# A change to a kernel

A Trainium2 kernel in Tile for eight cores. Each change is traced through the code before it is run; then its result is given, and at the end why.

## The inputs

From the reference program:

~~~python
kernel_name = 'mk_seq_preln_d1_jaxref_r4_07a966'
~~~

The reference program's inputs, by name, type and shape, before any split over the cores:

~~~text
L0_attn_x: bfloat16 [4, 512, 512]
L0_attn_Wq: bfloat16 [512, 512]
L0_attn_bq: bfloat16 [512]
L0_attn_Bq: bfloat16 [16, 512]
L0_attn_Aq: bfloat16 [512, 16]
L0_attn_Wk: bfloat16 [512, 512]
L0_attn_bk: bfloat16 [512]
L0_attn_Bk: bfloat16 [16, 512]
L0_attn_Ak: bfloat16 [512, 16]
L0_attn_Wv: bfloat16 [512, 512]
L0_attn_bv: bfloat16 [512]
L0_attn_Bv: bfloat16 [16, 512]
L0_attn_Av: bfloat16 [512, 16]
L0_attn_Wo: bfloat16 [512, 512]
L0_attn_bo: bfloat16 [512]
L0_attn_Bo: bfloat16 [16, 512]
L0_attn_Ao: bfloat16 [512, 16]
L0_ffn_w_gate: bfloat16 [512, 2048]
L0_ffn_w_up: bfloat16 [512, 2048]
L0_ffn_w_down: bfloat16 [2048, 512]
~~~

## The kernel

This version passes the check below.

~~~python
from concourse import mybir
import concourse.bass as bass
from concourse.libnrt import PhysicalAddress, get_dma_mask_from_physical
from concourse.replica_groups import logical_to_physical_core_id
from concourse.masks import make_identity
BF = mybir.dt.bfloat16
F32 = mybir.dt.float32
ALU = mybir.AluOpType
ACTF = mybir.ActivationFunctionType
AX = mybir.AxisListType
Pool = mybir.EngineType.Pool
def input_shard_spec():
    s = {"L0_attn_x": (("core_a", "core_b"), None, None)}
    for n in "qkv":
        s["L0_attn_W" + n] = ("hbm", None)
        s["L0_attn_A" + n] = ("hbm", None)
        s["L0_attn_b" + n] = ("hbm",)
    return s
def _peer(arm, r):
    base = arm.logical - arm.logical % 8
    phys = logical_to_physical_core_id(base + r, arm.node_id_4)
    pa = PhysicalAddress.from_phys(phys, node_id=arm.node_id_4)
    return pa, get_dma_mask_from_physical(arm.pa.phys, phys)
def kernel(tc, ins, outs):
    nc = tc.nc
    out = outs[0]
    g = lambda n: ins["L0_attn_" + n]
    PE, DVE, ACT, GP, SP = nc.tensor, nc.vector, nc.scalar, nc.gpsimd, nc.sync
    SCALE = 32 ** -0.5
    U32 = mybir.dt.uint32
    U16 = mybir.dt.uint16
    with tc.sbuf_pool(name="c", bufs=1) as cp, tc.sbuf_pool(name="w", bufs=2) as wp, tc.psum_pool(name="ps", bufs=1) as pp:
        T = lambda shape, name, dt=BF: cp.tile(shape, dt, name=name)
        psA = lambda shape, name, dt=F32: pp.tile(shape, dt, name=name, tag="A", bufs=2)
        psS = lambda shape, name, dt=F32: pp.tile(shape, dt, name=name, tag="S", bufs=2)
        psV = lambda shape, name, dt=F32: pp.tile(shape, dt, name=name, tag="V", bufs=2)
        wn = T([128, 3, 2, 512], "wn")
        xnat = T([128, 4, 512], "xnat")
        bnat = T([96, 512], "bnat")
        bon = T([16, 512], "bon")
        boT = T([128, 4, 16], "boT")
        anat = T([128, 3, 2, 16], "anat")
        bcol = T([128, 3, 2, 1], "bcol")
        won = T([128, 4, 512], "won")
        aon = T([128, 4, 16], "aon")
        aoT = T([33, 512], "aoT")
        rcv = T([128, 2, 256], "rcv")
        every = T([128, 8, 2, 512], "every")
        ident = T([128, 128], "ident")
        ones = T([128, 512], "ones")
        neg1 = T([128, 128], "neg1")
        ax = T([128, 3, 2, 128], "ax")
        stt = T([128, 4, 32], "stt")
        toT = T([33, 256], "toT")
        mcs = [T([128, 128], "mc%d" % i) for i in range(3)]
        zero = lambda eng, ap: eng.memset(ap.bitcast(U32), 0)
        DVE.memset(ones[:], 1.0)
        zero(DVE, bnat[:])
        make_identity(nc, ident[:])
        GP.memset(neg1[:], -1.0)
        half = T([128, 4, 2], "half", F32)
        GP.memset(half[:, :, 0:1], -0.5)
        GP.memset(half[:, :, 1:2], 0.5)
        epst = T([128, 1], "epst", F32)
        GP.memset(epst[:], 1e-5)
        zero(GP, ax[:])
        zero(GP, stt[:])
        for m in mcs:
            zero(GP, m[:])
        zero(GP, rcv[:])
        zero(GP, every[:])
        zero(GP, aoT[0:32, :])
        zero(GP, toT[0:32, :])
        GP.memset(toT[32:33, :], 1.0)
        pid = SP.partition_id()
        h = pid % 2
        ACT.dma_start(out=wn[:, 0], in_=g("Wq")[:, :].rearrange("(t p) d -> p t d", p=128))
        xr = g("x")[0]
        SP.dma_start(out=xnat[:, 0:2], in_=xr[bass.ds((1 - h) * 256, 256), :].rearrange("(t p) d -> p t d", p=128))
        SP.dma_start(out=xnat[:, 2:4], in_=xr[bass.ds(h * 256, 256), :].rearrange("(t p) d -> p t d", p=128))
        for i, n in enumerate("qkv"):
            SP.dma_start(out=bnat[(0, 16, 64)[i]:(0, 16, 64)[i] + 16, :], in_=g("B" + n)[:, :])
        SP.dma_start(out=wn[:, 1], in_=g("Wk")[:, :].rearrange("(t p) d -> p t d", p=128))
        for i, n in enumerate("qkv"):
            SP.dma_start(out=anat[:, i], in_=g("A" + n)[:, :].rearrange("(t p) r -> p t r", p=128))
        SP.dma_start(out=wn[:, 2], in_=g("Wv")[:, :].rearrange("(t p) d -> p t d", p=128))
        for i, n in enumerate("qkv"):
            SP.dma_start(out=bcol[:, i], in_=g("b" + n)[:].rearrange("(t p o) -> p t o", p=128, o=1))
        SP.dma_start(out=bon[:, 0:256], in_=g("Bo")[:, bass.ds(h * 256, 256)])
        SP.dma_start(out=bon[:, 256:512], in_=g("Bo")[:, bass.ds((1 - h) * 256, 256)])
        wov = g("Wo")
        SP.dma_start(out=won[:, :, 0:256], in_=wov[:, bass.ds(h * 256, 256)].rearrange("(t p) d -> p t d", p=128))
        SP.dma_start(out=won[:, :, 256:512], in_=wov[:, bass.ds((1 - h) * 256, 256)].rearrange("(t p) d -> p t d", p=128))
        SP.dma_start(out=aon[:], in_=g("Ao")[:, :].rearrange("(t p) r -> p t r", p=128))
        SP.dma_start(out=aoT[32:33, :], in_=g("bo")[:].rearrange("(o d) -> o d", o=1))
        wg = T([128, 4, 2048], "wg")
        wu = T([128, 4, 2048], "wu")
        wd = T([128, 4, 4, 512], "wd")
        wgv = ins["L0_ffn_w_gate"][:, :].rearrange("(t p) i -> p t i", p=128)
        wuv = ins["L0_ffn_w_up"][:, :].rearrange("(t p) i -> p t i", p=128)
        wdv = ins["L0_ffn_w_down"][:, :].rearrange("(b p a) d -> p b a d", p=128, a=4)
        for c in range(2):
            SP.dma_start(out=wg[:, :, c * 1024:(c + 1) * 1024], in_=wgv[:, :, c * 1024:(c + 1) * 1024])
            SP.dma_start(out=wu[:, :, c * 1024:(c + 1) * 1024], in_=wuv[:, :, c * 1024:(c + 1) * 1024])
            SP.dma_start(out=wd[:, 2 * c:2 * c + 2], in_=wdv[:, 2 * c:2 * c + 2])
        ACT.preload_act_table_set("natural_log_exp_and_others")
        with tc.collective(replica_groups=[list(range(8))], shared_outs=[every[:], rcv[:]], sems=3) as cc, tc.manual_schedule(engines={mybir.EngineType.PE, mybir.EngineType.Activation, mybir.EngineType.DVE}):
            p = psV([128, 512], "warm")
            for i in range(6):
                PE.matmul(p[:], ones[:, 0:128], ones[:], start=True, stop=True)
            wT = T([128, 4, 768], "wT")
            def wtr(i, eng):
                p = (psV if i == 2 else psS)([128, 4, 256], "wtp", BF)
                for ot in range(2):
                    for dt in range(4):
                        PE.transpose(p[:, dt, ot * 128:ot * 128 + 128], wn[:, i, ot, dt * 128:dt * 128 + 128], ident[:])
                eng(wT[:, :, i * 256:(i + 1) * 256], p[:])
            xT = T([128, 4, 512], "xT")
            st6 = T([128, 4, 6], "st6", F32)
            mv = T([128, 4, 2], "mv", F32)
            wtr(0, ACT.copy)
            def xtr(c):
                xp = psA([128, 4, 256], "xtp", BF)
                for t in (2 * c, 2 * c + 1):
                    for dt in range(4):
                        PE.transpose(xp[:, dt, (t % 2) * 128:(t % 2) * 128 + 128], xnat[:, t, dt * 128:dt * 128 + 128], ident[:])
                    DVE.bn_stats(st6[:, t], xnat[:, t])
                for t in (2 * c, 2 * c + 1):
                    DVE.bn_aggr(mv[:, t], st6[:, t])
                ACT.copy(xT[:, :, c * 256:c * 256 + 256], xp[:])
            xtr(0)
            bT = T([128, 4, 96], "bT")
            p = psV([128, 4, 96], "btp", BF)
            for dt in range(4):
                PE.transpose(p[:, dt], bnat[:, dt * 128:dt * 128 + 128], ident[0:96, 0:96])
            ACT.copy(bT[:], p[:])
            xtr(1)
            wtr(1, DVE.tensor_copy)
            rs = T([128, 4, 2], "rs", F32)
            lnv = T([128, 4, 1], "lnv", F32)
            rhl = T([128, 4, 2], "rhl")
            ACT.activation(lnv[:], mv[:, :, 1:2], ACTF.Ln, bias=epst[:])
            rstd, std = rs[:, :, 0:1], rs[:, :, 1:2]
            ACT.activation(rstd, lnv[:], ACTF.Exp, scale=-0.5)
            ACT.activation(std, lnv[:], ACTF.Exp, scale=0.5)
            wtr(2, ACT.copy)
            DVE.tensor_copy(stt[:, :, 0:2], mv[:, :, 0:1].to_broadcast([128, 4, 2]))
            DVE.tensor_tensor(stt[:, :, 2:4], mv[:, :, 0:1].to_broadcast([128, 4, 2]), stt[:, :, 0:2], ALU.subtract)
            DVE.tensor_copy(rhl[:, :, 0:1], rstd)
            DVE.tensor_tensor(rhl[:, :, 1:2], rstd, rhl[:, :, 0:1], ALU.subtract)
            DVE.tensor_copy(stt[:, :, 4:5], std)
            DVE.tensor_tensor(stt[:, :, 5:6], std, stt[:, :, 4:5], ALU.subtract)
            lt = T([128, 512], "lt")
            lp = psA([128, 512], "ltp")
            qT = T([128, 2, 512], "qT")
            kT = T([128, 2, 512], "kT")
            v = T([128, 4, 256], "v")
            axT = T([128, 768], "axT")
            pj = {}
            def pmain(hg, i, ps):
                p = pj[hg, i] = ps([128, 512], "qkp")
                c0 = i * 256 + hg * 128
                def mm(dt):
                    PE.matmul(p[:], wT[:, dt, c0:c0 + 128], xT[:, dt], start=(dt == 0), stop=False)
                return [lambda dt=dt: mm(dt) for dt in range(4)]
            def pfin(hg, i):
                p = pj[hg, i]
                c0 = i * 256 + hg * 128
                PE.matmul(p[:], axT[:, c0:c0 + 128], lt[:], start=False, stop=True)
                DVE.tensor_tensor((qT, kT)[i][:, hg], p[:], rbc[:], ALU.mult)
            def vproj(t):
                p = psV([128, 256], "vp")
                for dt in range(4):
                    PE.matmul(p[:], xT[:, dt, t * 128:t * 128 + 128], wT[:, dt, 512:768], start=(dt == 0), stop=False)
                PE.matmul(p[:], lt[:, t * 128:t * 128 + 128], axT[:, 512:768], start=False, stop=True)
                ACT.activation(v[:, t], p[:], ACTF.Copy, scale=rs[:, t, 0:1])
            bw = psV([128, 112], "bw")
            def wsums(p, c, i):
                for ot in range(2):
                    for dt in range(4):
                        c0 = i * 256 + ot * 128
                        PE.matmul(p[:, c + ot:c + ot + 1], wT[:, dt, c0:c0 + 128], ones[:, 0:1], start=(dt == 0), stop=(dt == 3))
            wsums(bw, 96, 0)
            for dt in range(4):
                PE.matmul(bw[:, 0:96], ones[:, 0:128], bT[:, dt], start=(dt == 0), stop=(dt == 3))
            for dt in range(2):
                PE.matmul(lp[0:96, :], bT[:, dt], xT[:, dt], start=(dt == 0), stop=False)
            wsums(bw, 98, 1)
            for dt in range(2, 4):
                PE.matmul(lp[0:96, :], bT[:, dt], xT[:, dt], start=False, stop=(dt == 3))
            wsums(bw, 100, 2)
            for t in range(4):
                PE.matmul(lp[96:128, t * 128:t * 128 + 128], stt[:, t], ident[:], start=True, stop=True, tile_position=(0, 96))
            ACT.copy(lt[:], lp[:])
            p = psV([128, 512], "rbp")
            for t in range(4):
                for e in range(2):
                    PE.matmul(p[:, t * 128:t * 128 + 128], rhl[:, t, e:e + 1].to_broadcast([128, 128]), ident[:], start=(e == 0), stop=(e == 1))
            rbc = T([128, 512], "rbc", F32)
            ACT.copy(rbc[:], p[:])
            for f in pmain(0, 0, psS):
                f()
            ab = T([128, 3, 2, 16], "ab", F32)
            abs_ = T([128, 3, 2], "abs_", F32)
            wsn = T([128, 3, 2, 1], "wsn", F32)
            DVE.tensor_tensor(ab[:, 0:2], anat[:, 0:2], bw[:, 0:32].rearrange("p (w o r) -> p w o r", w=2, o=1).to_broadcast([128, 2, 2, 16]), ALU.mult)
            DVE.tensor_tensor(ab[:, 2:3], anat[:, 2:3], bw[:, 64:80].rearrange("p (w o r) -> p w o r", w=1, o=1).to_broadcast([128, 1, 2, 16]), ALU.mult)
            DVE.tensor_reduce(abs_[:], ab[:], AX.X, ALU.add)
            for w, r in ((0, 0), (1, 16), (0, 32), (1, 48), (2, 64)):
                GP.tensor_scalar(ax[:, w, :, r:r + 16], anat[:, w], 0.5, 0.0, ALU.mult, ALU.add)
            GP.tensor_copy(ax[:, :, :, 100:102], bcol[:].to_broadcast([128, 3, 2, 2]))
            def axstep(n, w0, w1, wsp):
                w = slice(w0, w1)
                if n == 0:
                    DVE.scalar_tensor_tensor(wsn[:, w, :, 0], abs_[:, w], -0.5, wsp.rearrange("p (w o) -> p w o", o=2), ALU.mult, ALU.subtract)
                elif n == 1:
                    DVE.tensor_copy(ax[:, w, :, 96:97], wsn[:, w])
                elif n == 2:
                    DVE.tensor_tensor(ax[:, w, :, 97:98], wsn[:, w], ax[:, w, :, 96:97], ALU.subtract)
                elif n == 3:
                    DVE.tensor_copy(ax[:, w, :, 98:100], ax[:, w, :, 96:98])
                else:
                    p = psV([128, (w1 - w0) * 256], "axp", BF)
                    for i in range(w0, w1):
                        for ot in range(2):
                            c0 = (i - w0) * 256 + ot * 128
                            PE.transpose(p[:, c0:c0 + 128], ax[:, i, ot], ident[:])
                    ACT.copy(axT[:, w0 * 256:w1 * 256], p[:])
            for n in range(5):
                axstep(n, 0, 3, bw[:, 96:102])
            DVE.tensor_tensor(lt[32:64, :], lp[0:32, :], lt[0:32, :], ALU.subtract)
            for f in pmain(0, 1, psS):
                f()
            pfin(0, 0)
            pfin(0, 1)
            snd = T([128, 2, 256], "snd")
            own = T([128, 2, 256], "own")
            UN = [(0, 0), (1, 0), (0, 1), (1, 1), (2, 0), (2, 1), (3, 0), (3, 1)]
            st = {}
            def S(u, j):
                qt, hg = UN[u]
                s = psS([128, 512], "s")
                r = slice(32 * j, 32 * j + 32)
                PE.matmul(s[:], qT[r, hg, qt * 128:qt * 128 + 128], kT[r, hg, :], start=True, stop=True)
                DVE.tensor_reduce(mcs[u % 3][:, 32 * j:32 * j + 1], s[:], AX.X, ALU.max)
            def mx(u, nf):
                mf = psV([128, 512], "mf")
                for i in range(nf):
                    PE.matmul(mf[:, 128:512], ones[:, 0:128], ones[:, 0:384], start=True, stop=True)
                mp = mf[:, 0:64].bitcast(BF)
                PE.transpose(mp, mcs[u % 3][:], ident[:])
                st[u, "m"] = wp.tile([128, 1, 128], BF, name="mT", bufs=3)
                ACT.copy(st[u, "m"][:, 0], mp)
            def fill(n):
                mf = psV([128, 512], "mf")
                for i in range(n):
                    PE.matmul(mf[:, 128:512], ones[:, 0:128], ones[:, 0:384], start=True, stop=True)
            def ST(u, pr, extra):
                qt, hg = UN[u]
                a = psA([128, 2, 4, 128], "a")
                m = st[u, "m"]
                for e in range(2):
                    j = 2 * pr + e
                    PE.matmul(a[:, e], neg1[32 * j:32 * j + 1, :], m[32 * j:32 * j + 1].to_broadcast([1, 4, 128]), start=True, stop=False, skip_group_check=True)
                if extra:
                    extra.pop(0)()
                if len(extra) == 2:
                    extra.pop(0)()
                for kt in range(4):
                    for e in range(2):
                        j = 2 * pr + e
                        r = slice(32 * j, 32 * j + 32)
                        PE.matmul(a[:, e, kt], kT[r, hg, kt * 128:kt * 128 + 128], qT[r, hg, qt * 128:qt * 128 + 128], start=False, stop=(kt == 3), skip_group_check=True)
                    if kt == 1 and extra:
                        extra.pop(0)()
                while extra:
                    extra.pop(0)()
                P = wp.tile([128, 2, 4, 128], BF, name="P", bufs=4)
                st[u, pr] = P
                ACT.activation(P[:], a[:], ACTF.Exp, scale=SCALE)
            def PV(u):
                qt, hg = UN[u]
                ov = psV([128, 2, 128], "ov")
                for kt in range(4):
                    for j in range(4):
                        r = slice(32 * j, 32 * j + 32)
                        c0 = hg * 128 + 32 * j
                        PE.matmul(ov[r, 0], v[:, kt, c0:c0 + 32], st[u, j // 2][:, j % 2, kt], start=(kt == 0), stop=(kt == 3), tile_position=(0, 32 * j), skip_group_check=True)
                    for j in range(4):
                        r = slice(32 * j, 32 * j + 32)
                        PE.matmul(ov[r, 1], ones[:, 0:32], st[u, j // 2][:, j % 2, kt], start=False, stop=(kt == 3), tile_position=(0, 32 * j), skip_group_check=True)
                ls = wp.tile([128, 128], F32, name="ls")
                rc = wp.tile([128, 128], F32, name="rc")
                ACT.activation(ls[:], ov[:, 1], ACTF.Ln)
                ACT.activation(rc[:], ls[:], ACTF.Exp, scale=-1.0)
                st[u, "o"] = ov, rc
            def PVmul(u):
                qt, hg = UN[u]
                ov, rc = st[u, "o"]
                dst = (snd, own)[qt // 2]
                DVE.tensor_tensor(dst[:, hg, (qt % 2) * 128:(qt % 2) * 128 + 128], ov[:, 0], rc[:], ALU.mult)
            woT = T([128, 4, 512], "woT")
            def wotr(c):
                p = psV([128, 2, 512], "wop", BF)
                for dd in range(2):
                    for ot in range(4):
                        dt = 2 * c + dd
                        PE.transpose(p[:, dd, ot * 128:ot * 128 + 128], won[:, ot, dt * 128:dt * 128 + 128], ident[:])
                ACT.copy(woT[:, 2 * c:2 * c + 2], p[:])
            def aotr():
                p = psV([16, 512], "aop", BF)
                for ot in range(4):
                    PE.transpose(p[:, ot * 128:ot * 128 + 128], aon[:, ot], ident[:])
                ACT.activation(aoT[0:16, :], p[:], ACTF.Copy, scale=0.5)
                p = psV([128, 4, 16], "bop", BF)
                for dt in range(4):
                    PE.transpose(p[:, dt], bon[:, dt * 128:dt * 128 + 128], ident[0:16, 0:16])
                ACT.copy(boT[:], p[:])
            src = lambda dt: own[:, dt] if dt < 2 else rcv[:, dt - 2]
            x1 = T([128, 2, 512], "x1", F32)
            xn2 = T([128, 2, 512], "xn2")
            x2T = T([128, 4, 256], "x2T")
            s2 = T([128, 2, 6], "s2", F32)
            mv2 = T([128, 2, 2], "mv2", F32)
            r2 = T([128, 2, 1], "r2", F32)
            def oproj(t):
                tk = slice(t * 128, t * 128 + 128)
                p = psV([16, 128], "top")
                for dt in range(4):
                    PE.matmul(p[:], boT[:, dt], src(dt)[:, tk], start=(dt == 0), stop=(dt == 3))
                ACT.copy(toT[0:16, tk], p[:])
                p = psS([128, 512], "op")
                for dt in range(4):
                    PE.matmul(p[:], src(dt)[:, tk], woT[:, dt], start=(dt == 0), stop=False)
                PE.matmul(p[:], toT[:, tk], aoT[:], start=False, stop=True)
                DVE.tensor_tensor(x1[:, t], p[:], xnat[:, 2 + t], ALU.add)
                DVE.bn_stats(s2[:, t], x1[:, t])
                DVE.bn_aggr(mv2[:, t], s2[:, t])
                GP.tensor_scalar(r2[:, t], mv2[:, t, 1:2], 1e-5, 0.0, ALU.add, ALU.add)
                GP.tensor_tensor(r2[:, t], r2[:, t], half[:, 0, 0:1], ALU.pow)
                DVE.tensor_scalar(xn2[:, t], x1[:, t], mv2[:, t, 0:1], r2[:, t], ALU.subtract, ALU.mult)
            def x2tr(t):
                tk = slice(t * 128, t * 128 + 128)
                p = psV([128, 4, 128], "x2p", BF)
                for dt in range(4):
                    PE.transpose(p[:, dt], xn2[:, t, dt * 128:dt * 128 + 128], ident[:])
                DVE.tensor_copy(x2T[:, :, tk], p[:])
            hs = T([128, 2, 4, 4, 128], "hs")
            pdl = {}
            def gu(t, b):
                tk = slice(t * 128, t * 128 + 128)
                pd = psA([128, 2, 4, 128], "pd")
                for i, w in enumerate((wg, wu)):
                    for a in range(4):
                        for dt in range(4):
                            PE.matmul(pd[:, i, a], w[:, dt, b * 512 + a:b * 512 + 512:4], x2T[:, dt, tk], start=(dt == 0), stop=(dt == 3))
                pdl[t, b] = pd
            def gv(t, b):
                pd = pdl[t, b]
                W = lambda n, k: wp.tile([128, k, 128], BF, name=n)
                sg, hh, ha, mk, hi, lo, th = W("sg", 4), W("hh", 4), W("ha", 4), W("mk", 4), W("hi", 2), W("lo", 2), W("th", 2)
                ACT.activation(sg[:], pd[:, 0], ACTF.Silu)
                if (t, b) == (1, 3):
                    sel()
                DVE.tensor_tensor(hh[:], sg[:], pd[:, 1], ALU.mult)
                if (t, b) == (1, 3):
                    DVE.tensor_scalar(ha[:].bitcast(U16), hh[:].bitcast(U16), 0x7FFF, None, ALU.bitwise_and)
                else:
                    ACT.activation(ha[:], hh[:], ACTF.Abs)
                    sel()
                pend.append((t, b, hh, ha, mk, hi, lo, th))
                if (t, b) == (1, 3):
                    sel()
            pend = []
            def sel():
                if not pend:
                    return
                t, b, hh, ha, mk, hi, lo, th = pend.pop(0)
                DVE.tensor_tensor(hi[:], ha[:, 0:2], ha[:, 2:4], ALU.max)
                DVE.tensor_tensor(lo[:], ha[:, 0:2], ha[:, 2:4], ALU.min)
                DVE.tensor_tensor(th[:, 0], hi[:, 0], hi[:, 1], ALU.min)
                DVE.tensor_tensor(th[:, 1], lo[:, 0], lo[:, 1], ALU.max)
                DVE.tensor_tensor(th[:, 0], th[:, 0], th[:, 1], ALU.max)
                DVE.tensor_tensor(mk[:], ha[:], th[:, 0:1].to_broadcast([128, 4, 128]), ALU.is_ge)
                DVE.tensor_tensor(hs[:, t, b], hh[:], mk[:], ALU.mult)
            mine = T([128, 2, 512], "mine")
            ov_ = out[:, :, :].rearrange("b l d -> (b l) d").rearrange("(r t p) d -> p r t d", r=8, p=128)
            def down(t, b):
                if b == 0:
                    st["d", t] = psS([128, 512], "dp")
                p = st["d", t]
                for a in range(4):
                    PE.matmul(p[:], hs[:, t, b, a], wd[:, b, a], start=(b == 0 and a == 0), stop=(b == 3 and a == 3))
                if b < 3:
                    return
                DVE.tensor_tensor(mine[:, t], p[:], x1[:, t], ALU.add)
                for arm in tc.SwitchCoreId([Pool]):
                    r = arm.logical % 8
                    if r:
                        pa, mask = _peer(arm, 0)
                        cc.remote_dma(every[:, r, t], mine[:, t], remote_sem=cc.sems[1 + t], pid=pa.pnc, routing_id=pa.rid, dma_engine_mask=mask)
                    else:
                        tot = 0
                        for q in range(1, 8):
                            phys = logical_to_physical_core_id(arm.logical - arm.logical % 8 + q, arm.node_id_4)
                            tot += get_dma_mask_from_physical(phys, arm.pa.phys).bit_count()
                        cc.wait_inc(cc.sems[1 + t], tot, acquire=[every[:, :, t]])
                SP.dma_start(out=ov_[:, 0, t], in_=mine[:, t])
                SP.dma_start(out=ov_[:, 1:4, t], in_=every[:, 1:4, t])
                (ACT if t else SP).dma_start(out=ov_[:, 4:8, t], in_=every[:, 4:8, t])
            f = pmain(1, 0, psA)
            for x in f:
                x()
            S(0, 0)
            S(0, 1)
            wotr(0)
            S(0, 2)
            pfin(1, 0)
            f = pmain(1, 1, psA)
            f[0]()
            f[1]()
            S(0, 3)
            f[2]()
            f[3]()
            S(1, 2)
            mx(0, 0)
            S(1, 3)
            pfin(1, 1)
            ST(0, 0, [])
            vproj(0)
            S(1, 0)
            vproj(1)
            S(1, 1)
            ST(0, 1, [lambda: S(2, 2)])
            vproj(2)
            S(2, 3)
            vproj(3)
            mx(1, 0)
            S(2, 0)
            wotr(1)
            S(2, 1)
            for u in range(1, 8):
                ST(u, 0, [lambda j=j: S(u + 2, j) for j in (2, 3)] if u < 6 else [])
                if u < 7:
                    mx(u + 1, 3)
                else:
                    fill(3)
                PV(u - 1)
                ST(u, 1, ([lambda: S(u + 2, 0)] if u < 6 else []) + [lambda: PVmul(u - 1)] + ([lambda: S(u + 2, 1)] if u < 6 else []))
                if u == 4:
                    aotr()
                if u == 4:
                    for arm in tc.SwitchCoreId([Pool]):
                        r = arm.logical % 8
                        pa, mask = _peer(arm, r ^ 1)
                        cc.remote_dma(rcv[:], snd[:], remote_sem=cc.sems[0], pid=pa.pnc, routing_id=pa.rid, dma_engine_mask=mask)
                        cc.wait_inc(cc.sems[0], mask.bit_count(), acquire=[rcv[:]])
                if u == 6:
                    oproj(0)
            x2tr(0)
            PV(7)
            PVmul(7)
            gu(0, 0)
            oproj(1)
            gv(0, 0)
            gu(0, 1)
            gv(0, 1)
            gu(0, 2)
            gv(0, 2)
            x2tr(1)
            gu(0, 3)
            gv(0, 3)
            down(0, 0)
            gu(1, 0)
            gv(1, 0)
            down(0, 1)
            gu(1, 1)
            gv(1, 1)
            down(0, 2)
            gu(1, 2)
            gv(1, 2)
            down(0, 3)
            gu(1, 3)
            gv(1, 3)
            for b in range(4):
                down(1, b)
~~~

## The check

Each version is built for the chip and then run in the instruction-level simulator with its race detector on. The run must end, and the outputs must be finite and agree with the reference within bounds. A version can fail by a data race, a semaphore race, a deadlock, NaN or inf, wrong values, a read of memory that it has not written, or a refusal by the build. The simulator fills memory that was never written with NaN and refuses most reads of bytes that still belong to an earlier tile. Tile gives a tile its slot at its first write; tiles of one tag take their slots in the order in which the code first writes them, while other ready work may be reordered; a deadlock over slots is found when the kernel is built.

## Change 1, to the kernel above

~~~diff
--- before.py
+++ after.py
@@ -32,8 +32,8 @@
     with tc.sbuf_pool(name="c", bufs=1) as cp, tc.sbuf_pool(name="w", bufs=2) as wp, tc.psum_pool(name="ps", bufs=1) as pp:
         T = lambda shape, name, dt=BF: cp.tile(shape, dt, name=name)
         psA = lambda shape, name, dt=F32: pp.tile(shape, dt, name=name, tag="A", bufs=2)
-        psS = lambda shape, name, dt=F32: pp.tile(shape, dt, name=name, tag="S", bufs=2)
-        psV = lambda shape, name, dt=F32: pp.tile(shape, dt, name=name, tag="V", bufs=2)
+        psS = lambda shape, name, dt=F32: pp.tile(shape, dt, name=name, tag="S", bufs=3)
+        psV = lambda shape, name, dt=F32: pp.tile(shape, dt, name=name, tag="V", bufs=1)
         wn = T([128, 3, 2, 512], "wn")
         xnat = T([128, 4, 512], "xnat")
         bnat = T([96, 512], "bnat")
@@ -110,7 +110,7 @@
                 PE.matmul(p[:], ones[:, 0:128], ones[:], start=True, stop=True)
             wT = T([128, 4, 768], "wT")
             def wtr(i, eng):
-                p = (psV if i == 2 else psS)([128, 4, 256], "wtp", BF)
+                p = psS([128, 4, 256], "wtp", BF)
                 for ot in range(2):
                     for dt in range(4):
                         PE.transpose(p[:, dt, ot * 128:ot * 128 + 128], wn[:, i, ot, dt * 128:dt * 128 + 128], ident[:])
@@ -192,7 +192,7 @@
             for t in range(4):
                 PE.matmul(lp[96:128, t * 128:t * 128 + 128], stt[:, t], ident[:], start=True, stop=True, tile_position=(0, 96))
             ACT.copy(lt[:], lp[:])
-            p = psV([128, 512], "rbp")
+            p = psS([128, 512], "rbp")
             for t in range(4):
                 for e in range(2):
                     PE.matmul(p[:, t * 128:t * 128 + 128], rhl[:, t, e:e + 1].to_broadcast([128, 128]), ident[:], start=(e == 0), stop=(e == 1))
@@ -244,7 +244,7 @@
                 PE.matmul(s[:], qT[r, hg, qt * 128:qt * 128 + 128], kT[r, hg, :], start=True, stop=True)
                 DVE.tensor_reduce(mcs[u % 3][:, 32 * j:32 * j + 1], s[:], AX.X, ALU.max)
             def mx(u, nf):
-                mf = psV([128, 512], "mf")
+                mf = psS([128, 512], "mf")
                 for i in range(nf):
                     PE.matmul(mf[:, 128:512], ones[:, 0:128], ones[:, 0:384], start=True, stop=True)
                 mp = mf[:, 0:64].bitcast(BF)
@@ -252,7 +252,7 @@
                 st[u, "m"] = wp.tile([128, 1, 128], BF, name="mT", bufs=3)
                 ACT.copy(st[u, "m"][:, 0], mp)
             def fill(n):
-                mf = psV([128, 512], "mf")
+                mf = psS([128, 512], "mf")
                 for i in range(n):
                     PE.matmul(mf[:, 128:512], ones[:, 0:128], ones[:, 0:384], start=True, stop=True)
             def ST(u, pr, extra):
@@ -262,19 +262,13 @@
                 for e in range(2):
                     j = 2 * pr + e
                     PE.matmul(a[:, e], neg1[32 * j:32 * j + 1, :], m[32 * j:32 * j + 1].to_broadcast([1, 4, 128]), start=True, stop=False, skip_group_check=True)
-                if extra:
-                    extra.pop(0)()
-                if len(extra) == 2:
-                    extra.pop(0)()
+                for f in extra:
+                    f()
                 for kt in range(4):
                     for e in range(2):
                         j = 2 * pr + e
                         r = slice(32 * j, 32 * j + 32)
                         PE.matmul(a[:, e, kt], kT[r, hg, kt * 128:kt * 128 + 128], qT[r, hg, qt * 128:qt * 128 + 128], start=False, stop=(kt == 3), skip_group_check=True)
-                    if kt == 1 and extra:
-                        extra.pop(0)()
-                while extra:
-                    extra.pop(0)()
                 P = wp.tile([128, 2, 4, 128], BF, name="P", bufs=4)
                 st[u, pr] = P
                 ACT.activation(P[:], a[:], ACTF.Exp, scale=SCALE)
@@ -301,18 +295,18 @@
                 DVE.tensor_tensor(dst[:, hg, (qt % 2) * 128:(qt % 2) * 128 + 128], ov[:, 0], rc[:], ALU.mult)
             woT = T([128, 4, 512], "woT")
             def wotr(c):
-                p = psV([128, 2, 512], "wop", BF)
+                p = psS([128, 2, 512], "wop", BF)
                 for dd in range(2):
                     for ot in range(4):
                         dt = 2 * c + dd
                         PE.transpose(p[:, dd, ot * 128:ot * 128 + 128], won[:, ot, dt * 128:dt * 128 + 128], ident[:])
                 ACT.copy(woT[:, 2 * c:2 * c + 2], p[:])
             def aotr():
-                p = psV([16, 512], "aop", BF)
+                p = psS([16, 512], "aop", BF)
                 for ot in range(4):
                     PE.transpose(p[:, ot * 128:ot * 128 + 128], aon[:, ot], ident[:])
                 ACT.activation(aoT[0:16, :], p[:], ACTF.Copy, scale=0.5)
-                p = psV([128, 4, 16], "bop", BF)
+                p = psS([128, 4, 16], "bop", BF)
                 for dt in range(4):
                     PE.transpose(p[:, dt], bon[:, dt * 128:dt * 128 + 128], ident[0:16, 0:16])
                 ACT.copy(boT[:], p[:])
@@ -440,23 +434,25 @@
             wotr(1)
             S(2, 1)
             for u in range(1, 8):
-                ST(u, 0, [lambda j=j: S(u + 2, j) for j in (2, 3)] if u < 6 else [])
-                if u < 7:
+                n = u < 6
+                ST(u, 0, ([lambda: S(u + 2, 2)] if n else []) + ([lambda: PVmul(u - 2)] if u > 1 else []) + ([lambda: S(u + 2, 3)] if n else []))
+                if u == 7:
+                    oproj(0)
+                    fill(2)
+                else:
                     mx(u + 1, 3)
-                else:
-                    fill(3)
+                ST(u, 1, [lambda j=j: S(u + 2, j) for j in (0, 1)] if n else [])
                 PV(u - 1)
-                ST(u, 1, ([lambda: S(u + 2, 0)] if u < 6 else []) + [lambda: PVmul(u - 1)] + ([lambda: S(u + 2, 1)] if u < 6 else []))
                 if u == 4:
                     aotr()
-                if u == 4:
+                if u == 5:
                     for arm in tc.SwitchCoreId([Pool]):
                         r = arm.logical % 8
                         pa, mask = _peer(arm, r ^ 1)
                         cc.remote_dma(rcv[:], snd[:], remote_sem=cc.sems[0], pid=pa.pnc, routing_id=pa.rid, dma_engine_mask=mask)
                         cc.wait_inc(cc.sems[0], mask.bit_count(), acquire=[rcv[:]])
-                if u == 6:
-                    oproj(0)
+            PVmul(6)
+            fill(2)
             x2tr(0)
             PV(7)
             PVmul(7)
~~~

### Trace

1. The hunks in order.
 - Tag S goes from `bufs=2` to `bufs=3`, and tag V from `bufs=2` to `bufs=1`.
 - `wtr` always takes `psS`; tile 2 of it used V before.
 - `rbp` moves from V to S.
 - `mf` in `mx` and in `fill` moves from V to S.
 - `ST` runs all of `extra` after the two `neg1` matmuls, before the `kT`/`qT` matmuls.
 - `wop`, `aop` and `bop` move from V to S.
 - The `u` loop: `PVmul(u - 2)` joins `ST(u, 0)`; `ST(u, 1)` comes before `PV(u - 1)`; the exchange of `snd` moves from u=4 to u=5; `oproj(0)` moves from the end of u=6 to inside u=7; `PVmul(6)` and `fill(2)` follow the loop.

2. PSUM space. The largest A tile is `[128, 2, 4, 128]` in fp32: 4096 bytes a partition, two banks, times 2 slots = 4 banks. The S tiles are at most 2048 bytes: `[128, 512]` fp32, `[128, 4, 256]` bf16 and `[128, 2, 512]` bf16. S takes 3 banks. The V tiles are also at most 2048 bytes (`axp` is 768 × 2 = 1536), so V takes 1. The sum is 8, and the Trainium skill's PSUM page gives 8 banks a partition. It fits with nothing over.

3. V with one slot, before attention. Each V tile's last reader must not depend on the next V tile's first write or on work queued behind it, because PE, ACT and DVE keep the written order.
 - `warm` has no reader outside PE.
 - `btp` is read by `ACT.copy(bT[:], p[:])`, ahead of `wsums(bw, 96, 0)`, the first write of `bw`.
 - `bw` lives long: the last reads are the two `ab` multiplies and `axstep(0, ...)`. Is another V tile written meanwhile? `rbp` stood there, but it is now in S. `pmain(0, 0, psS)` is S as well. The next V tile is `axp` at n=4, after the n=0 read.
 - `axp` is drained by `ACT.copy(axT...)`, before `vproj(0)`; each `vp` is drained by its own ACT activation.
 No wait points backwards here.

4. S with three slots, before attention. The order is wtp0, wtp1, wtp2, rbp, qkp(0,0), qkp(0,1), then the scores. Each wtp has its copy inside `wtr`, and rbp is copied to `rbc` at once. The two qkp tiles are alive together until `pfin(0, 0)` and `pfin(0, 1)`, and no S tile is first written between the second and its `pfin`. Each `s` is consumed by its `tensor_reduce` and each `wop` by its copy. At most two long-lived tiles meet three slots.
 The A tag is untouched there: xtp, xtp, ltp, then qkp(1,0) and qkp(1,1). `lp` has its last read in the `lt[32:64, :]` subtract, before them.

5. V in the loop: can `ov` hold the only slot while another V tile waits for it on an earlier PE instruction?
 - u=1: `ST(1,0)` has no PVmul. `PV(0)` writes ov0.
 - u=2: `ST(2,0)` issues `PVmul(0)`, the last reader of ov0. Then `PV(1)` writes ov1.
 - u=4: `PVmul(2)`, `PV(3)`, then `aotr()`, whose two tiles are in S. With ov3 still held, this placement in S is what avoids a cycle.
 - u=5: `PVmul(3)`, then `PV(4)`.
 - u=7: `PVmul(5)` frees the slot. `oproj(0)` writes `top` in V and `ACT.copy(toT...)` drains it. `PV(6)` then writes ov6.
 - After the loop: `PVmul(6)`, `x2tr(0)` with its copy, `PV(7)`, `PVmul(7)`, and the `top` of `oproj(1)`.
 `mx` and `fill` no longer use V. Every release precedes the next claim.

6. Engine cycles. `PVmul(u - 2)` on DVE waits for `rc` from ACT, issued in the preceding iteration behind exponentials whose PE work was also issued earlier. In u=7, the `toT` copy on ACT follows the Exp of `ST(7,0)`, and PE issued both inputs before. `x2tr(0)` waits for `xn2`, which waits for GpSimd's `r2`, which waits for earlier `bn_aggr` writes. No loop closes.

7. The `P` ring has `bufs=4`. Putting `ST(u,1)` before `PV(u - 1)` raises the live count: P(u-1,0), P(u-1,1), P(u,0) and P(u,1) make exactly 4. A fifth would have to be P(u+1,0), written in the next iteration, after `PV(u - 1)` has read the two oldest. At u=1 the four are those of units 0 and 1; at u=7 those of 6 and 7, read by `PV(6)` and `PV(7)`. Four suffices.
 `ls` and `rc` have 2 slots; rc(u-2) is read before `PV(u - 1)` and at most one other is pending.

8. `mcs` and `mT`. In u, `S(u + 2, j)` writes `mcs[(u + 2) % 3]` while `mx(u + 1)` reads `mcs[(u + 1) % 3]`. At u=1 these are mcs[0] and mcs[2]: mcs[0] was last read by `mx(0, 0)` before the loop, and all four columns of unit 2 were written by `S(2,2)`, `S(2,3)`, `S(2,0)`, `S(2,1)`. At u=5 `S(7, j)` writes mcs[1] and `mx(6)` reads mcs[0]; at u=6 `mx(7)` reads mcs[1], complete since u=5. The `mT` ring of 3 holds units u and u+1.
 The lambdas bind `u` late, but `ST` calls them in the same trip; `j` is bound by default.

9. `ST` accumulation. The `neg1` matmuls with `start=True` fill each of the two banks of `a`. The extras then write S banks or run `PVmul` on the V bank. Could an extra's `start=True` clear bits of `a`? The skill's PSUM page limits the clearing to the output's bank and quadrants, and S and A have distinct banks. The later `start=False` matmuls still add. In `PV`, `ov[r, 1]` still follows the `start` of `ov[r, 0]` on the same quadrant.
 `mf` in S writes columns 128:512, then the transpose writes 0:64, and only those are read.

10. The exchange. `snd` takes units 0 to 3, for `UN` gives them qt 0 and 1. `PVmul(3)` now runs in `ST(5,0)`, and the `remote_dma` runs at the end of u=5, later. Left at u=4 it would have missed unit 3; it was moved along. The wait on `cc.sems[0]` still expects `mask.bit_count()` once, with `acquire=[rcv[:]]`, and both peers send before waiting. `rcv` is first read in `oproj(0)` at u=7, after this block.

11. `oproj(0)` reads columns 0:128 of `own`, for qt=2: units 4 and 5. `PVmul(4)` is in u=6 and `PVmul(5)` in `ST(7,0)`, directly ahead. `boT` and `aoT` come from `aotr()` at u=4, `woT` from before the loop. `oproj(1)` needs units 6 and 7: `PVmul(6)` after the loop and `PVmul(7)` both precede it. PVmul covers 0 to 7 once each.

12. The tail. `dp` holds one S slot across four `down` calls; with `oproj` finished, no other S tile competes except the next `dp`, after `mine` has been computed. `pd` in A is drained by its `gv` before two more are claimed.

13. Weighing. Space closes at 8 banks, the rings close at their limits, and data arrives before each moved read. The riskiest new access is the single V slot at u=7, where `top` follows ov5; `PVmul(u - 2)` in `ST(u, 0)` closes it, one call before `oproj(0)`. The forecast is a pass.

Verdict before the run: it passes the check (chance of passing: 91 in 100).

### Result

The version passed the check.

## Why change 1 passed

A near version deadlocked:

~~~text
concourse.bass_interp.DeadlockException: Deadlock detected!
Tile aop_839 (needed by I-840, InstMatmult from kernel.py::307) is waiting for a slot of tag 'V' of pool 'ps' (bufs=1); all of that tag's slots are held by ov_802.
If the tiles on a line above must be live at the same time, raise bufs= for their tag or give some of them another tag.
Core 0, ins I-841, InstMatmult from kernel.py::307 deadlocked waiting for instruction I-840, InstMatmult from kernel.py::307 to start in instruction I-841
Core 0, ins I-842, InstMatmult from kernel.py::307 deadlocked waiting for instruction I-840, InstMatmult from kernel.py::307 to start in instruction I-842
[cut]
~~~

From that version to this one:

~~~diff
--- before.py
+++ after.py
@@ -296,5 +296,5 @@
             woT = T([128, 4, 512], "woT")
             def wotr(c):
-                p = psV([128, 2, 512], "wop", BF)
+                p = psS([128, 2, 512], "wop", BF)
                 for dd in range(2):
                     for ot in range(4):
@@ -303,9 +303,9 @@
                 ACT.copy(woT[:, 2 * c:2 * c + 2], p[:])
             def aotr():
-                p = psV([16, 512], "aop", BF)
+                p = psS([16, 512], "aop", BF)
                 for ot in range(4):
                     PE.transpose(p[:, ot * 128:ot * 128 + 128], aon[:, ot], ident[:])
                 ACT.activation(aoT[0:16, :], p[:], ACTF.Copy, scale=0.5)
-                p = psV([128, 4, 16], "bop", BF)
+                p = psS([128, 4, 16], "bop", BF)
                 for dt in range(4):
                     PE.transpose(p[:, dt], bon[:, dt * 128:dt * 128 + 128], ident[0:16, 0:16])
@@ -446,5 +446,5 @@
                 if u == 4:
                     aotr()
-                if u == 4:
+                if u == 5:
                     for arm in tc.SwitchCoreId([Pool]):
                         r = arm.logical % 8
~~~

The tightest place is u=4, where `PV(3)` has filled the only V slot and `aotr()` runs next. The last reader of that `ov` is `PVmul(3)`, which this version issues in `ST(5, 0)`. `p = psS([16, 512], "aop", BF)` and the matching `bop` line keep `aotr()` away from that slot; both are drained by ACT copies at once.

The near version had `psV` there. Its message says `aop_839` waits for tag 'V' with bufs=1, held by `ov_802`; the message gives no unit, but with one slot, claimed in code order, the holder is the V tile first written just before `aop`, which is that of `PV(3)`. On DVE, `PVmul(3)` stands behind the `tensor_reduce` of `S(7, 2)`, whose matmul stands behind the `aop` transpose on PE, and the engines under `tc.manual_schedule` keep the written order. That closes the cycle. The rule comes from the message and the code: a slot's last reader must not depend on work queued behind the tile that wants the slot. The earlier passing kernel had two V slots and issued `PVmul(3)` in `ST(4, 1)`, before `aotr()`.

`if u == 5:` answers a second hazard: at u=4 the send would precede `PVmul(3)`, so `snd[:, 1, 128:256]` would be unwritten. That outcome was not run, since the deadlock came first.

The trace in hindsight. The forecast was right. Step 5 decided it: at u=4, "with ov3 still held, this placement in S is what avoids a cycle", which is the near version's deadlock. Step 10 also named the second hazard, "Left at u=4 it would have missed unit 3"; the passing version does not have it, because `PVmul(3)` comes earlier in the same u=5 trip than the send. Recounted: 4 + 3 + 1 = 8 banks, four live `P` tiles, units 0 to 3 in `snd`. The pass settles that these limits suffice in the build and the simulator; it settles nothing about the chip.

To carry over. When a change cuts a PSUM tag to one slot and delays the last reader of its tile, check every other tile of that tag first written in between, and every send that reads what the delayed instruction writes.
